# A change to a kernel

A Trainium2 kernel in raw Bass. Each change is traced through the code before it is run; then its result is given, and at the end why.

## The inputs

From the reference program:

~~~python
kernel_name = 'mk_gnn_resnorm_d1_gnn_r8_da2d11'
~~~

The reference program's inputs, by name, type and shape:

~~~text
x: float32 [6250, 128]
src: int32 [100000]
dst: int32 [100000]
L0_gnn_W_msg_1: float32 [128, 128]
L0_gnn_b_msg_1: float32 [128]
L0_gnn_W_msg_2: float32 [128, 128]
L0_gnn_b_msg_2: float32 [128]
L0_gnn_W_msg_3: float32 [128, 128]
L0_gnn_b_msg_3: float32 [128]
L0_gnn_W_att_1: float32 [256, 1]
L0_gnn_b_att_1: float32 [1]
L0_gnn_W_att_2: float32 [256, 1]
L0_gnn_b_att_2: float32 [1]
L0_gnn_W_att_3: float32 [256, 1]
L0_gnn_b_att_3: float32 [1]
L0_gnn_W_c1: float32 [256, 128]
L0_gnn_b_c1: float32 [128]
L0_gnn_W_c2: float32 [128, 128]
L0_gnn_b_c2: float32 [128]
~~~

## The kernel

This version passes the check below. Parts that the changes do not touch are left out, as marked.

~~~python
import concourse.bass as bass
import concourse.mybir as mybir
from contextlib import ExitStack
P = 128
HEADS = 3
WIN = 48
TILES = 2
GROUP = TILES * P
ROW = P + HEADS
CHUNK = 4
COLS = CHUNK * P
DONE = float(1 << 20)
FLT_MAX = 3.4028234663852886e38
EPS = 1e-5
RING = 8
N_EXP = 3
N_WT = 4
N_SUM = 3
N_QW = 2
REGS = 16
def gnn_program(nc, x, src, dst, w_msg, b_msg, w_att, b_att, w_c1, b_c1, w_c2, b_c2, table, out):
    f32, bf16, i32 = mybir.dt.float32, mybir.dt.bfloat16, mybir.dt.int32
    ALU, ACT, AX = mybir.AluOpType, mybir.ActivationFunctionType, mybir.AxisListType.X
    n_nodes = x.shape[0]
    n_edges = src.shape[0]
    n_blocks = -(-n_nodes // P)
    n_cols = n_blocks * P
    n_pad = -(-max(n_cols, n_nodes + WIN) // 32) * 32
    n_chunks = -(-n_blocks // CHUNK)
    n_groups = -(-n_edges // GROUP)
    n_rows = -(-n_groups // P)
    full_groups = n_edges // GROUP
    tail_edges = n_edges - full_groups * GROUP
    def blocks_of(c):
        return min(CHUNK, n_blocks - c * CHUNK)
    def nodes_of(c):
        return min(COLS, n_nodes - c * COLS)
    def block_nodes(i):
        return min(P, n_nodes - i * P)
    def tile_edges(g, h):
        return min(P, n_edges - g * GROUP - h * P)
    ctx = ExitStack()
    with ctx:
        def sb(name, shape, dt=f32):
            return ctx.enter_context(nc.sbuf_tensor(name, shape, dt))
        def sem(name):
            return ctx.enter_context(nc.semaphore(name))
        x_rows = sb("x_rows", [P, n_blocks, P])
        x_t = sb("x_t", [P, n_cols])
        acc = sb("acc", [P, HEADS + 1, n_pad])
        split = sb("split", [3 * HEADS, n_pad], bf16)
# ... lines 52 to 54 left out
        wc1 = sb("wc1", [P, 2, P])
# ... lines 56 to 63 left out
        ident = sb("ident", [P, P])
        ident_bf = sb("ident_bf", [P, P], bf16)
        pick = sb("pick", [3 * HEADS, HEADS, P], bf16)
# ... lines 67 to 71 left out
        eps_col = sb("eps_col", [P, 1])
# ... lines 73 to 82 left out
        WORK = 5400
        work = sb("work", [P, WORK])
        def area(at, *dims):
            n = 1
            for d in dims:
                n *= d
            view = work[:, at:at + n]
            if len(dims) == 2:
                view = view.rearrange("p (a b) -> p a b", a=dims[0])
            if len(dims) == 3:
                view = view.rearrange("p (a b c) -> p a b c", a=dims[0], b=dims[1])
            if len(dims) == 4:
                view = view.rearrange("p (a b c d) -> p a b c d", a=dims[0], b=dims[1], c=dims[2])
            return view, at + n
        bank = [ctx.enter_context(nc.psum_tensor(f"bank{i}", [P, 512], f32)) for i in range(8)]
        def bank_bf(i):
            return bank[i][:, :].bitcast(bf16)
        h1, at = area(0, 2, COLS)
        h2, at = area(at, 2, COLS)
        msg, at = area(at, 2, CHUNK, P)
        rows, at = area(at, 2, CHUNK, ROW)
        src_f, at = area(at, n_rows, GROUP)
# ... lines 105 to 133 left out
        SPLIT_STEPS = 5
        def split_parts(dve, chain, blocks):
            value = per_node[:, blocks, 0:HEADS]
            for j in range(3):
                part = parts[:, blocks, j * HEADS:(j + 1) * HEADS]
                chain(dve.tensor_copy(part, value))
                if j < 2:
                    chain(dve.tensor_tensor(part_rest[:, blocks, :], value, part, ALU.subtract))
                    value = part_rest[:, blocks, :]
        def transpose_parts(pe, to, blocks):
            for i in blocks:
                at = (i - blocks[0]) * P
                last = pe.transpose(to[0:3 * HEADS, at:at + P], parts[:, i, :], ident_bf[:, :])
            return last
        def chained(eng, s):
            count = [0]
            def chain(instruction):
                count[0] += 1
                instruction.then_inc(s, 1)
                eng.wait_ge(s, count[0])
                return count[0]
            return chain
        def column(v):
            return v.rearrange("(p o) -> p o", o=1)
        with nc.Block() as block:
            @block.sync
            def _(sp):
                for c in range(n_chunks):
                    n = nodes_of(c)
                    if n == COLS:
                        to = x_rows[:, c * CHUNK:(c + 1) * CHUNK, :]
                        of = x[c * COLS:(c + 1) * COLS, :].rearrange("(i p) f -> p i f", p=P)
                    else:
                        assert n <= P
                        to, of = x_rows[0:n, c * CHUNK, :], x[c * COLS:n_nodes, :]
                    sp.dma_start(to, of).then_inc(s_x[c], 16)
                sp.wait_ge(s_idz, 2)
                for j, ids in enumerate((src, dst)):
                    r, done = 0, 0
                    for r in range(full_groups // P):
                        sp.dma_start(ids_i[:, j, r, :],
                                      ids[r * P * GROUP:(r + 1) * P * GROUP].rearrange("(p e) -> p e", e=GROUP)
                                      ).then_inc(s_ids, 16)
                        done = (r + 1) * P
                    left = full_groups - done
                    if left:
                        sp.dma_start(ids_i[0:left, j, done // P, :],
                                      ids[done * GROUP:full_groups * GROUP].rearrange("(p e) -> p e", e=GROUP)
                                      ).then_inc(s_ids, 16)
                    if tail_edges:
                        p, r = full_groups % P, full_groups // P
                        sp.dma_start(ids_i[p:p + 1, j, r, 0:tail_edges],
                                      ids[full_groups * GROUP:n_edges].rearrange("(p e) -> p e", p=1)
                                      ).then_inc(s_ids, 16)
                for to, of in ((bc1[:, :], column(b_c1)), (bc2_all[:, :], b_c2.partition_broadcast(P)),
                               (wc1[:, :, :], w_c1.rearrange("(h p) f -> p h f", p=P)), (wc2[:, :], w_c2)):
                    sp.dma_start(to, of).then_inc(s_wu, 16)
                for c in range(n_chunks):
                    n = nodes_of(c)
                    sp.wait_ge(s_row, c + 1)
                    if n == COLS:
                        to = table[c * COLS:(c + 1) * COLS, :].rearrange("(i p) f -> p i f", p=P)
                        of = rows[:, c % 2, :, :]
                    else:
                        to, of = table[c * COLS:n_nodes, :], rows[0:n, c % 2, 0, :]
                    sp.dma_start(to, of).then_inc(s_tab[c % 2], 16)
                for j in range(2):
                    sp.wait_ge(s_tab[j], 16 * len(range(j, n_chunks, 2)))
            @block.scalar
            def _(act):
                for to, of, s in ((w1, w_msg[0], s_wb[0]), (b1, column(b_msg[0]), s_wb[0]),
                                  (w2, w_msg[1], s_wb[1]), (b2, column(b_msg[1]), s_wb[1]),
                                  (w3, w_msg[2], s_wb[2]), (b3_all, b_msg[2].partition_broadcast(P), s_wb[2])):
                    act.dma_start(to[:, :], of).then_inc(s, 16)
                act.wait_ge(s_wb[0], 32)
                for c in range(n_chunks + 4):
                    if c < n_chunks:
                        n = nodes_of(c)
                        act.wait_ge(s_tr, c + 1)
                        act.copy(x_t[:, c * COLS:c * COLS + n], bank[T_BANK][:, 0:n]).then_inc(s_xt, 1)
                    if 1 <= c <= n_chunks:
                        n = nodes_of(c - 1)
                        act.wait_ge(s_l1, c)
                        if c >= 3:
                            act.wait_ge(s_l2, c - 2)
                        act.activation(h1[:, (c - 1) % 2, 0:n], bank[L1_BANK][:, 0:n], ACT.Relu,
                                       bias=b1[:, 0:1]).then_inc(s_h1, 1)
                    if c >= 4:
                        d, n = c - 4, blocks_of(c - 4) * P
                        act.wait_ge(s_pt, d + 1)
                        act.copy(split[:, d * COLS:d * COLS + n],
                                 bank_bf(PARTS_BANK)[0:3 * HEADS, 0:n]).then_inc(s_pc, 1)
            @block.vector
            def _(dve):
                chain = chained(dve, s_cdve)
                dve.memset(eps_col[:, :], EPS)
                dve.memset(split[:, n_cols:n_pad], 0.0)
                dve.memset(x_t[:, n_nodes:n_cols], 0.0)
                chain(dve.memset(per_node[:, :, :], 0.0))
                dve.wait_ge(s_const, 6)
                chain(dve.tensor_copy(ident_bf[:, :], ident[:, :]))
                chain(dve.tensor_copy(columns[:, :], columns_i[:, :]))
                dve.wait_ge(s_wb[1], 32)
                split_chain = chained(dve, s_split)
                for c in range(n_chunks + 1):
                    if c < n_chunks:
                        n = nodes_of(c)
                        dve.wait_ge(s_l2, c + 1)
                        if c >= 2:
                            dve.wait_ge(s_l3, c - 1)
                        dve.tensor_scalar(h2[:, c % 2, 0:n], bank[L2_BANK][:, 0:n], b2[:, 0:1], 0.0,
                                          ALU.add, ALU.max).then_inc(s_h2, 1)
                    if c == 0:
                        dve.wait_ge(s_wb[2], 32)
                        dve.wait_ge(s_wl, 16 * 3 * HEADS)
                        dve.wait_ge(s_wu, 64)
                    if c >= 1:
# ... lines 251 to 259 left out
                        dve.tensor_tensor(per_node[0:m, mine, 0:HEADS], logits[:, :, HEADS:2 * HEADS],
                                          b_logit[0:m, :].unsqueeze(1).to_broadcast([m, nb, HEADS]),
                                          ALU.add).then_inc(s_pq, 1)
                        dve.tensor_tensor(msg[0:m, d % 2, 0:nb, :],
                                          bank[L3_BANK + d % 2][0:m, 0:nb * P].rearrange(
                                              "p (i f) -> p i f", f=P),
                                          b3_all[0:m, :].unsqueeze(1).to_broadcast([m, nb, P]),
                                          ALU.add).then_inc(s_msg, 1)
                        dve.wait_ge(s_tr, d + 1)
                        here = x_rows[0:m, mine, :]
# ... lines 270 to 282 left out
            @block.gpsimd
            def _(pool):
                pool.memset(ids_i[:, 0, :, :], 0).then_inc(s_idz, 1)
                pool.memset(ids_i[:, 1, :, :], int(DONE)).then_inc(s_idz, 1)
                pool.memset(ident[:, :], 0.0).then_inc(s_const, 1)
                pool.memset(pick[:, :, :], 0.0).then_inc(s_const, 1)
                pool.iota(columns_i[:, :], pattern=[[1, WIN]], base=0,
                          channel_multiplier=0).then_inc(s_const, 1)
                pool.wait_ge(s_const, 3)
                pool.affine_select(out=ident[:, :], in_=ident[:, :], compare_op=ALU.not_equal, fill=1.0,
                                   base=0, pattern=[[-1, P]], channel_multiplier=1).then_inc(s_const, 1)
                for part in range(3):
                    pool.affine_select(out=pick[:, :, :], in_=pick[:, :, :], compare_op=ALU.not_equal,
                                       fill=1.0, base=-HEADS * part, pattern=[[-1, HEADS], [0, P]],
                                       channel_multiplier=1).then_inc(s_const, 1)
                    pool.wait_ge(s_const, 5 + part)
                for k in range(HEADS):
                    for h in range(2):
                        pool.dma_start(w_logit[:, h * HEADS + k:h * HEADS + k + 1],
                                       w_att[k][h * P:(h + 1) * P, :]).then_inc(s_wl, 16)
                    pool.dma_start(b_logit[:, k:k + 1], b_att[k].partition_broadcast(P)).then_inc(s_wl, 16)
                step = -(-HEADS * n_pad // n_chunks)
                acc_flat = acc[:, 0:HEADS, :].rearrange("p k n -> p (k n)")
                pool.memset(acc[:, HEADS, n_ids:n_pad], 0.0)
                for c in range(n_chunks):
                    pool.memset(acc_flat[:, c * step:min((c + 1) * step, HEADS * n_pad)], 0.0)
                    nb, m = blocks_of(c), min(nodes_of(c), P)
                    pool.wait_ge(s_msg, c + 1)
                    pool.tensor_scalar_max(rows[0:m, c % 2, 0:nb, 0:P], msg[0:m, c % 2, 0:nb, :],
                                           0.0).then_inc(s_row, 1)
                    if c == n_chunks // 2 + 1:
                        pool.wait_ge(s_idf, 1)
                        pool.memset(acc[:, HEADS, 0:n_ids], 0.0)
            @block.tensor
            def _(pe):
                pe.wait_ge(s_const, 4)
                for s in range(n_chunks + 4):
                    if s < n_chunks:
                        c = s
                        pe.wait_ge(s_x[c], 16)
                        if c >= 1:
                            pe.wait_ge(s_xt, c)
                        for i in range(blocks_of(c)):
                            m = block_nodes(c * CHUNK + i)
                            last = pe.transpose(bank[T_BANK][:, i * P:i * P + m],
                                                x_rows[0:m, c * CHUNK + i, :], ident[0:m, 0:m])
                        last.then_inc(s_tr, 1)
                    if 0 <= s - 1 < n_chunks:
                        c, n = s - 1, nodes_of(s - 1)
                        if c == 0:
                            pe.wait_ge(s_wb[0], 32)
                        pe.wait_ge(s_xt, c + 1)
                        if c >= 1:
                            pe.wait_ge(s_h1, c)
                        pe.matmul(bank[L1_BANK][:, 0:n], w1[:, :], x_t[:, c * COLS:c * COLS + n],
                                  start=True, stop=True).then_inc(s_l1, 1)
                    if 0 <= s - 2 < n_chunks:
                        c, n = s - 2, nodes_of(s - 2)
                        if c == 0:
                            pe.wait_ge(s_wb[1], 32)
                        pe.wait_ge(s_h1, c + 1)
                        if c >= 1:
                            pe.wait_ge(s_h2, c)
                        pe.matmul(bank[L2_BANK][:, 0:n], w2[:, :], h1[:, c % 2, 0:n],
                                  start=True, stop=True).then_inc(s_l2, 1)
                    if 0 <= s - 4 < n_chunks:
                        c = s - 4
                        if c == 0:
                            pe.wait_ge(s_cdve, 2)
                        pe.wait_ge(s_split, SPLIT_STEPS * (c + 1))
                        if c >= 1:
                            pe.wait_ge(s_pc, c)
                        transpose_parts(pe, bank_bf(PARTS_BANK),
                                        range(c * CHUNK, c * CHUNK + blocks_of(c))).then_inc(s_pt, 1)
                    if 0 <= s - 3 < n_chunks:
                        c = s - 3
# ... lines 359 to 364 left out
                        if c >= 2:
                            pe.wait_ge(s_msg, c - 1)
                        for i in range(blocks_of(c)):
                            b = c * CHUNK + i
                            m = block_nodes(b)
                            pe.matmul(bank[L3_BANK + c % 2][0:m, i * P:(i + 1) * P],
# ... lines 371 to 384 left out
        gath, at = area(0, RING * TILES, ROW)
# ... lines 386 to 388 left out
        expo, at = area(at, N_EXP, HEADS + 1, TILES * WIN)
        mask, at = area(at, N_EXP, TILES, WIN)
        wt, at = area(at, N_WT, HEADS + 1, TILES * WIN)
        a_sum, at = area(at, N_WT, TILES, HEADS + 1)
        assert at <= WORK
        s_first = sem("s_first")
        s_prep = sem("s_prep")
        s_ptr = sem("s_ptr")
        s_gath = [sem(f"s_gath{j}") for j in range(RING * TILES)]
# ... lines 398 to 405 left out
        s_last = sem("s_last")
        more_reg = nc.alloc_registers("more")
        nc.br("pass_start")
        with nc.body("pass_start", valid_engines=mybir.ALL_ENGINES):
            with nc.Block() as block:
                def window_registers(eng):
                    regs = {}
                    def window(g):
                        if g % REGS == 0:
                            n = min(REGS, n_groups - g)
                            fresh = [eng.alloc_register(f"win{g + j}") for j in range(n)]
                            eng.load(fresh, win_row[0:1, g:g + n])
                            for j in range(n):
                                regs[g + j] = eng.snap(fresh[j], donate=True, min_val=0, max_val=n_nodes)
                        return regs.pop(g)
                    return window
                @block.gpsimd
                def _(pool):
                    for g in range(n_groups):
                        if g >= RING:
                            pool.wait_ge(s_sum, g - RING + 1)
                        for h in range(TILES):
                            m = tile_edges(g, h)
                            slot = (g % RING) * TILES + h
                            pool.indirect_dma_start(
                                out=gath[0:m, slot, :], out_offset=None, in_=table[:, :],
                                in_offset=bass.IndirectOffsetOnAxis(ap=src_t[0:m, h, g:g + 1], axis=0),
                            ).then_inc(s_gath[slot], 16)
                def rows_landed(eng, g, h):
                    eng.wait_ge(s_gath[(g % RING) * TILES + h], 16 * (g // RING + 1))
                @block.tensor
                def _(pe):
                    pe.wait_ge(s_prep, 3)
                    for h in range(TILES):
                        for r in range(n_rows):
                            last = pe.transpose(bank[h][:, r * P:(r + 1) * P],
                                                dist[:, r, h * P:(h + 1) * P], ident[:, :])
                    last.then_inc(s_ptr, 1)
                    for r in range(n_rows):
                        pe.transpose(bank[2][0:1, r * P:(r + 1) * P], win_col[:, r:r + 1], ident[:, :])
                    pe.wait_ge(s_prep, 6)
                    pe.transpose(bank[3][0:1, 0:P], least[:, :], ident[:, :]).then_inc(s_ptr, 1)
                    pe.wait_ge(s_prep, 9)
                    window = window_registers(pe)
                    def q_window(g):
                        start = window(g)
                        if g >= N_QW:
                            pe.wait_ge(s_exp, g - N_QW + 1)
                        for k in range(HEADS):
                            last = pe.matmul(bank[g % N_QW][:, k * WIN:(k + 1) * WIN], pick[:, k, :],
                                             split[:, bass.ds(start, WIN)], start=True, stop=True)
                        last.then_inc(s_qw, 1)
                    for g in range(N_QW):
                        q_window(g)
                    pe.wait_ge(s_fill, 1)
                    for g in range(n_groups):
                        sums = bank[N_QW + g % N_SUM]
                        tiles = [h for h in range(TILES) if tile_edges(g, h) > 0]
                        pe.wait_ge(s_wt, g + 1)
                        if g >= N_SUM:
                            pe.wait_ge(s_acc, g - N_SUM + 1)
                        for h in tiles:
                            m = tile_edges(g, h)
                            rows_landed(pe, g, h)
                            pe.matmul(sums[:, 0:HEADS * WIN],
                                      gath[0:m, (g % RING) * TILES + h, 0:P],
                                      wt[0:m, g % N_WT, 0:HEADS, h * WIN:(h + 1) * WIN],
                                      start=h == tiles[0], stop=h == tiles[-1])
                        pe.wait_ge(s_as, g + 1)
                        for h in tiles:
                            m = tile_edges(g, h)
                            last = pe.matmul(sums[0:HEADS + 1, HEADS * WIN:(HEADS + 1) * WIN],
                                             a_sum[0:m, g % N_WT, h, :],
                                             wt[0:m, g % N_WT, HEADS, h * WIN:(h + 1) * WIN],
                                             start=h == tiles[0], stop=h == tiles[-1])
                        last.then_inc(s_sum, 1)
                        if g + N_QW < n_groups:
                            q_window(g + N_QW)
                @block.scalar
                def _(act):
                    for g in range(n_groups):
                        act.wait_ge(s_qw, g + 1)
                        if g >= N_EXP:
                            act.wait_ge(s_wt, g - N_EXP + 1)
                        for h in range(TILES):
                            m = tile_edges(g, h)
                            rows_landed(act, g, h)
                            slot = (g % RING) * TILES + h
                            for k in range(HEADS):
                                last = act.activation(expo[0:m, g % N_EXP, k, h * WIN:(h + 1) * WIN],
                                                      bank[g % N_QW][0:m, k * WIN:(k + 1) * WIN], ACT.Exp,
                                                      bias=gath[0:m, slot, P + k:P + k + 1])
                        last.then_inc(s_exp, 1)
                @block.vector
                def _(dve):
# ... lines 501 to 526 left out
                    def masks(g):
                        if g >= N_EXP:
                            dve.wait_ge(s_wt, g - N_EXP + 1)
                        for h in range(TILES):
                            last = dve.tensor_scalar(mask[:, g % N_EXP, h, :], columns[:, :],
                                                     dst_t[:, h, g:g + 1], FLT_MAX, ALU.is_equal, ALU.mult)
                        last.then_inc(s_mask, 1)
                    def add_sums(g):
                        start = window(g)
                        dve.wait_ge(s_sum, g + 1)
                        if g >= 1:
                            dve.wait_ge(s_acc, g)
                        here = acc[:, :, bass.ds(start, WIN)]
                        dve.tensor_tensor(here, here,
                                          bank[N_QW + g % N_SUM][:, 0:(HEADS + 1) * WIN].rearrange(
                                              "p (k w) -> p k w", w=WIN), ALU.add).then_inc(s_acc, 1)
                    masks(0)
                    for g in range(n_groups):
# ... lines 545 to 551 left out
                        dve.scalar_tensor_tensor(wt[:, g % N_WT, :, :], expo[:, g % N_EXP, :, :], 1.0,
                                                 both.unsqueeze(1).to_broadcast([P, HEADS + 1, TILES * WIN]),
                                                 ALU.max, ALU.min).then_inc(s_wt, 1)
                        if g >= 1:
                            add_sums(g - 1)
                        dve.wait_ge(s_wt, g + 1)
                        dve.tensor_reduce(
                            a_sum[:, g % N_WT, :, 0:HEADS].rearrange("p h k -> p k h"),
                            wt[:, g % N_WT, 0:HEADS, :].rearrange("p k (h w) -> p k h w", h=TILES),
                            AX, ALU.add).then_inc(s_as, 1)
                    add_sums(n_groups - 1)
            nc.regs_load(more_reg, more[0:1, 0:1])
            nc.all_engine_barrier(sems_to_clear=range(s_first.num, s_last.num + 1))
            nc.br_cmp(more_reg, 0, on_true="pass_end", on_false="pass_start", comp_op="IS_EQ",
                      engines=mybir.ALL_ENGINES)
        nc.switch_bb("pass_end")
        hidden, at = area(0, 2, COLS)
        y, at = area(at, 3, CHUNK, P)
        res, at = area(at, 3, CHUNK, P)
        stats, at = area(at, 2, CHUNK, 6)
        moments, at = area(at, 2, CHUNK, 2)
        deviation, at = area(at, 2, CHUNK)
        assert at <= WORK
        s_at = sem("s_at")
        s_d3 = sem("s_d3")
        s_pt3 = sem("s_pt3")
        s_pc3 = sem("s_pc3")
        s_bs = sem("s_bs")
        s_sc = sem("s_sc")
        s_01 = sem("s_01")
        s_u1 = sem("s_u1")
        s_hid = sem("s_hid")
        s_u2 = sem("s_u2")
        s_y = sem("s_y")
        s_chain = sem("s_chain")
        s_var = sem("s_var")
        s_dev = sem("s_dev")
        s_res = sem("s_res")
        s_out = [sem(f"s_out{j}") for j in range(3)]
        SCALE_STEPS = 3 + SPLIT_STEPS
        BANK_BLOCKS = 8
        scale_blocks = [range(i, min(i + BANK_BLOCKS, n_blocks)) for i in range(0, n_blocks, BANK_BLOCKS)]
        n_part_banks = len(scale_blocks)
        with nc.Block() as block:
            @block.tensor
            def _(pe):
                for i in range(n_blocks):
                    last = pe.transpose(bank[7][:, i * 4:(i + 1) * 4], acc[0:4, HEADS, i * P:(i + 1) * P],
                                        ident[0:4, 0:4])
                last.then_inc(s_at, 1)
                for b, blocks in enumerate(scale_blocks):
                    pe.wait_ge(s_d3, SCALE_STEPS * (1 if b == 0 else 2))
                    transpose_parts(pe, bank_bf(b), blocks).then_inc(s_pt3, 1)
                pe.wait_ge(s_pc3, n_part_banks)
                def broadcast(c):
                    if c >= 1:
                        pe.wait_ge(s_sc, c)
                    n = nodes_of(c)
                    for k in range(HEADS):
                        last = pe.matmul(bank[k][:, 0:n], pick[:, k, :], split[:, c * COLS:c * COLS + n],
                                         start=True, stop=True)
                    last.then_inc(s_bs, 1)
                def second(c):
                    pe.wait_ge(s_hid, c + 1)
                    if c >= 2:
                        pe.wait_ge(s_y, c - 1)
                    for i in range(blocks_of(c)):
                        m = block_nodes(c * CHUNK + i)
                        last = pe.matmul(bank[5 + c % 2][0:m, i * P:(i + 1) * P],
                                         hidden[:, c % 2, i * P:i * P + m], wc2[:, :], start=True, stop=True)
                    last.then_inc(s_u2, 1)
                broadcast(0)
                for c in range(n_chunks):
                    n = nodes_of(c)
                    cols = slice(c * COLS, c * COLS + n)
                    if c >= 2:
                        pe.wait_ge(s_hid, c - 1)
                    pe.matmul(bank[3 + c % 2][:, 0:n], wc1[:, 0, :], x_t[:, cols], start=True, stop=False)
                    if c + 1 < n_chunks:
                        broadcast(c + 1)
                    pe.wait_ge(s_sc, c + 1)
                    pe.matmul(bank[3 + c % 2][:, 0:n], wc1[:, 1, :], acc[:, 2, cols], start=False, stop=False)
                    pe.wait_ge(s_01, c + 1)
                    pe.matmul(bank[3 + c % 2][:, 0:n], wc1[:, 1, :], acc[:, 0, cols],
                              start=False, stop=True).then_inc(s_u1, 1)
                    if c >= 1:
                        second(c - 1)
                second(n_chunks - 1)
            @block.gpsimd
            def _(pool):
                for c in range(n_chunks):
                    cols = slice(c * COLS, c * COLS + nodes_of(c))
                    pool.wait_ge(s_sc, c + 1)
                    pool.tensor_tensor(acc[:, 0, cols], acc[:, 0, cols], acc[:, 1, cols],
                                       ALU.add).then_inc(s_01, 1)
            @block.scalar
            def _(act):
                for b, blocks in enumerate(scale_blocks):
                    act.wait_ge(s_pt3, b + 1)
                    act.copy(split[:, blocks[0] * P:(blocks[-1] + 1) * P],
                             bank_bf(b)[0:3 * HEADS, 0:len(blocks) * P]).then_inc(s_pc3, 1)
                def deviations(c):
                    m, nb = min(nodes_of(c), P), blocks_of(c)
                    act.wait_ge(s_var, c + 1)
                    act.activation(deviation[0:m, c % 2, 0:nb], moments[0:m, c % 2, 0:nb, 1], ACT.Sqrt,
                                   bias=eps_col[0:m, 0:1]).then_inc(s_dev, 1)
                for c in range(n_chunks):
                    n = nodes_of(c)
                    act.wait_ge(s_u1, c + 1)
                    if c >= 2:
                        act.wait_ge(s_u2, c - 1)
                    act.activation(hidden[:, c % 2, 0:n], bank[3 + c % 2][:, 0:n], ACT.Relu,
                                   bias=bc1[:, 0:1]).then_inc(s_hid, 1)
                    if c >= 1:
                        deviations(c - 1)
                deviations(n_chunks - 1)
            @block.vector
            def _(dve):
                chain = chained(dve, s_d3)
                dve.wait_ge(s_at, 1)
                for blocks in (slice(0, BANK_BLOCKS), slice(BANK_BLOCKS, n_blocks)):
                    some = per_node[:, blocks, :]
                    n = blocks.stop - blocks.start
                    chain(dve.tensor_scalar_max(some, bank[7][:, blocks.start * 4:blocks.stop * 4].rearrange(
                        "p (i j) -> p i j", j=4), 1.0))
                    chain(dve.reciprocal(some, some))
                    chain(dve.scalar_tensor_tensor(
                        some[:, :, 0:HEADS], some[:, :, 0:HEADS], 1.0 / HEADS,
                        some[:, :, HEADS:HEADS + 1].to_broadcast([P, n, HEADS]), ALU.mult, ALU.mult))
                    split_parts(dve, chain, blocks)
                chain = chained(dve, s_chain)
                def scale(c):
                    cols = slice(c * COLS, c * COLS + nodes_of(c))
                    dve.wait_ge(s_bs, c + 1)
                    for k in range(HEADS):
                        last = dve.tensor_tensor(acc[:, k, cols], acc[:, k, cols],
                                                 bank[k][:, 0:nodes_of(c)], ALU.mult)
                    last.then_inc(s_sc, 1)
                def moments_of(c):
                    m, nb = min(nodes_of(c), P), blocks_of(c)
                    dve.wait_ge(s_u2, c + 1)
                    if c >= 3:
                        dve.wait_ge(s_res, c - 2)
                    dve.tensor_tensor(y[0:m, c % 3, 0:nb, :],
                                      bank[5 + c % 2][0:m, 0:nb * P].rearrange("p (i f) -> p i f", f=P),
                                      x_rows[0:m, c * CHUNK:c * CHUNK + nb, :], ALU.add).then_inc(s_y, 1)
                    dve.wait_ge(s_y, c + 1)
                    for i in range(nb):
                        last = dve.bn_stats(stats[0:m, c % 2, i, :], y[0:m, c % 3, i, :])
                    chain(last)
                    for i in range(nb):
                        last = dve.bn_aggr(moments[0:m, c % 2, i, :], stats[0:m, c % 2, i, :])
                    last.then_inc(s_var, 1)
                def normalise(c):
                    m, nb = min(nodes_of(c), P), blocks_of(c)
                    dve.wait_ge(s_dev, c + 1)
                    chain(dve.reciprocal(deviation[0:m, c % 2, 0:nb], deviation[0:m, c % 2, 0:nb]))
                    if c >= 3:
                        dve.wait_ge(s_out[c % 3], 16 * (c // 3))
                    for i in range(nb):
                        last = dve.tensor_scalar(res[0:m, c % 3, i, :], y[0:m, c % 3, i, :],
                                                 moments[0:m, c % 2, i, 0:1], deviation[0:m, c % 2, i:i + 1],
                                                 ALU.subtract, ALU.mult)
                    last.then_inc(s_res, 1)
                scale(0)
                for c in range(n_chunks + 2):
                    if c + 1 < n_chunks:
                        scale(c + 1)
                    if 0 <= c - 1 < n_chunks:
                        moments_of(c - 1)
                    if 0 <= c - 2 < n_chunks:
                        normalise(c - 2)
            @block.sync
            def _(sp):
                for c in range(n_chunks):
                    n = nodes_of(c)
                    sp.wait_ge(s_res, c + 1)
                    if n == COLS:
                        to = out[c * COLS:(c + 1) * COLS, :].rearrange("(i p) f -> p i f", p=P)
                        of = res[:, c % 3, :, :]
                    else:
                        to, of = out[c * COLS:n_nodes, :], res[0:n, c % 3, 0, :]
                    sp.dma_start(to, of).then_inc(s_out[c % 3], 16)
                for j in range(3):
                    sp.wait_ge(s_out[j], 16 * len(range(j, n_chunks, 3)))
_INS = ["x", "src", "dst",
        "L0_gnn_W_msg_1", "L0_gnn_W_msg_2", "L0_gnn_W_msg_3", "L0_gnn_b_msg_1", "L0_gnn_b_msg_2", "L0_gnn_b_msg_3",
        "L0_gnn_W_att_1", "L0_gnn_W_att_2", "L0_gnn_W_att_3", "L0_gnn_b_att_1", "L0_gnn_b_att_2", "L0_gnn_b_att_3",
        "L0_gnn_W_c1", "L0_gnn_b_c1", "L0_gnn_W_c2", "L0_gnn_b_c2"]
def kernel(**inputs):
# ... lines 742 to 746 left out
    for name in _INS:
        v = np.ascontiguousarray(inputs[name])
        arrays[f"in_{name}"] = v
        a[name.replace("L0_gnn_", "")] = nc.dram_tensor(
            f"in_{name}", v.shape, mybir.dt.from_np(v.dtype), kind="ExternalInput").ap()
    n, d = inputs["x"].shape
    table = nc.dram_tensor("message_table", (n, ROW), mybir.dt.float32, kind="Internal").ap()
    out = nc.dram_tensor("out", (n, d), mybir.dt.float32, kind="ExternalOutput").ap()
# ... lines 755 to 760 left out
~~~

## The check

Each version is built for the chip and then run in the instruction-level simulator with its race detector on. The run must end, and the outputs must be finite and agree with the reference within bounds. A version can fail by a data race, a semaphore race, a deadlock, NaN or inf, wrong values, a read of memory that it has not written, or a refusal by the build. The simulator fills memory that was never written with NaN and refuses most reads of bytes that still belong to an earlier tile.

## Change 1, to the kernel above

~~~diff
--- before.py
+++ after.py
@@ -206,7 +206,7 @@
                                   (w3, w_msg[2], s_wb[2]), (b3_all, b_msg[2].partition_broadcast(P), s_wb[2])):
                     act.dma_start(to[:, :], of).then_inc(s, 16)
                 act.wait_ge(s_wb[0], 32)
-                for c in range(n_chunks + 4):
+                for c in range(n_chunks + 5):
                     if c < n_chunks:
                         n = nodes_of(c)
                         act.wait_ge(s_tr, c + 1)
@@ -218,8 +218,8 @@
                             act.wait_ge(s_l2, c - 2)
                         act.activation(h1[:, (c - 1) % 2, 0:n], bank[L1_BANK][:, 0:n], ACT.Relu,
                                        bias=b1[:, 0:1]).then_inc(s_h1, 1)
-                    if c >= 4:
-                        d, n = c - 4, blocks_of(c - 4) * P
+                    if c >= 5:
+                        d, n = c - 5, blocks_of(c - 5) * P
                         act.wait_ge(s_pt, d + 1)
                         act.copy(split[:, d * COLS:d * COLS + n],
                                  bank_bf(PARTS_BANK)[0:3 * HEADS, 0:n]).then_inc(s_pc, 1)
@@ -316,7 +316,7 @@
             @block.tensor
             def _(pe):
                 pe.wait_ge(s_const, 4)
-                for s in range(n_chunks + 4):
+                for s in range(n_chunks + 5):
                     if s < n_chunks:
                         c = s
                         pe.wait_ge(s_x[c], 16)
@@ -345,8 +345,8 @@
                             pe.wait_ge(s_h2, c)
                         pe.matmul(bank[L2_BANK][:, 0:n], w2[:, :], h1[:, c % 2, 0:n],
                                   start=True, stop=True).then_inc(s_l2, 1)
-                    if 0 <= s - 4 < n_chunks:
-                        c = s - 4
+                    if 0 <= s - 5 < n_chunks:
+                        c = s - 5
                         if c == 0:
                             pe.wait_ge(s_cdve, 2)
                         pe.wait_ge(s_split, SPLIT_STEPS * (c + 1))
@@ -431,6 +431,10 @@
                                 out=gath[0:m, slot, :], out_offset=None, in_=table[:, :],
                                 in_offset=bass.IndirectOffsetOnAxis(ap=src_t[0:m, h, g:g + 1], axis=0),
                             ).then_inc(s_gath[slot], 16)
+                    for j in range(RING * TILES):
+                        pool.wait_ge(s_gath[j], 16 * sum(
+                            (g % RING) * TILES + h == j for g in range(n_groups) for h in range(TILES)
+                            if tile_edges(g, h) > 0))
                 def rows_landed(eng, g, h):
                     eng.wait_ge(s_gath[(g % RING) * TILES + h], 16 * (g // RING + 1))
                 @block.tensor
@@ -561,79 +565,109 @@
                             AX, ALU.add).then_inc(s_as, 1)
                     add_sums(n_groups - 1)
             nc.regs_load(more_reg, more[0:1, 0:1])
+            nc.br_cmp(more_reg, 0, on_true="pass_end", on_false="pass_again", comp_op="IS_EQ",
+                      engines=mybir.ALL_ENGINES)
+        with nc.body("pass_again", valid_engines=mybir.ALL_ENGINES):
+            nc.gpsimd.dma_reset(range(s_first.num, s_last.num + 1))
             nc.all_engine_barrier(sems_to_clear=range(s_first.num, s_last.num + 1))
-            nc.br_cmp(more_reg, 0, on_true="pass_end", on_false="pass_start", comp_op="IS_EQ",
-                      engines=mybir.ALL_ENGINES)
+            nc.br("pass_start")
         nc.switch_bb("pass_end")
         hidden, at = area(0, 2, COLS)
         y, at = area(at, 3, CHUNK, P)
         res, at = area(at, 3, CHUNK, P)
-        stats, at = area(at, 2, CHUNK, 6)
-        moments, at = area(at, 2, CHUNK, 2)
-        deviation, at = area(at, 2, CHUNK)
+        square, at = area(at, CHUNK, P)
+        total, at = area(at, 3, CHUNK)
+        less_mean, at = area(at, 3, CHUNK)
+        spread, at = area(at, 3, CHUNK)
+        deviation, at = area(at, 3, CHUNK)
+        shift, at = area(at, 3, CHUNK)
         assert at <= WORK
+        BANK_BLOCKS = 8
+        SCALE_STEPS = 3 + SPLIT_STEPS
+        stretches = [range(0, CHUNK), range(CHUNK, CHUNK + BANK_BLOCKS), range(CHUNK + BANK_BLOCKS, n_blocks)]
+        loads = [(n, stretch[i:i + BANK_BLOCKS]) for n, stretch in enumerate(stretches)
+                 for i in range(0, len(stretch), BANK_BLOCKS)]
+        SUMS_BANK, LOAD_BANKS = 7, (5, 6)
+        HEAD_BANKS, U1_BANKS, U2_BANKS = (0, 1, 2), (3, 4), (5, 6)
         s_at = sem("s_at")
         s_d3 = sem("s_d3")
         s_pt3 = sem("s_pt3")
         s_pc3 = sem("s_pc3")
         s_bs = sem("s_bs")
         s_sc = sem("s_sc")
-        s_01 = sem("s_01")
+        s_hs = sem("s_hs")
         s_u1 = sem("s_u1")
         s_hid = sem("s_hid")
         s_u2 = sem("s_u2")
         s_y = sem("s_y")
-        s_chain = sem("s_chain")
-        s_var = sem("s_var")
+        s_mean = sem("s_mean")
+        s_sq = sem("s_sq")
         s_dev = sem("s_dev")
+        s_rec = sem("s_rec")
+        s_sh = sem("s_sh")
         s_res = sem("s_res")
         s_out = [sem(f"s_out{j}") for j in range(3)]
-        SCALE_STEPS = 3 + SPLIT_STEPS
-        BANK_BLOCKS = 8
-        scale_blocks = [range(i, min(i + BANK_BLOCKS, n_blocks)) for i in range(0, n_blocks, BANK_BLOCKS)]
-        n_part_banks = len(scale_blocks)
         with nc.Block() as block:
             @block.tensor
             def _(pe):
-                for i in range(n_blocks):
-                    last = pe.transpose(bank[7][:, i * 4:(i + 1) * 4], acc[0:4, HEADS, i * P:(i + 1) * P],
-                                        ident[0:4, 0:4])
-                last.then_inc(s_at, 1)
-                for b, blocks in enumerate(scale_blocks):
-                    pe.wait_ge(s_d3, SCALE_STEPS * (1 if b == 0 else 2))
-                    transpose_parts(pe, bank_bf(b), blocks).then_inc(s_pt3, 1)
-                pe.wait_ge(s_pc3, n_part_banks)
+                def sums(n):
+                    for i in stretches[n]:
+                        last = pe.transpose(bank[SUMS_BANK][:, i * 4:(i + 1) * 4],
+                                            acc[0:4, HEADS, i * P:(i + 1) * P], ident[0:4, 0:4])
+                    last.then_inc(s_at, 1)
+                def scales(b):
+                    n, blocks = loads[b]
+                    pe.wait_ge(s_d3, SCALE_STEPS * (n + 1))
+                    if b >= 2:
+                        pe.wait_ge(s_pc3, b - 1)
+                    transpose_parts(pe, bank_bf(LOAD_BANKS[b % 2]), blocks).then_inc(s_pt3, 1)
                 def broadcast(c):
                     if c >= 1:
                         pe.wait_ge(s_sc, c)
+                    pe.wait_ge(s_pc3, 1 + next(b for b, (_, blocks) in enumerate(loads)
+                                               if c * CHUNK + blocks_of(c) - 1 in blocks))
                     n = nodes_of(c)
                     for k in range(HEADS):
-                        last = pe.matmul(bank[k][:, 0:n], pick[:, k, :], split[:, c * COLS:c * COLS + n],
-                                         start=True, stop=True)
+                        last = pe.matmul(bank[HEAD_BANKS[k]][:, 0:n], pick[:, k, :],
+                                         split[:, c * COLS:c * COLS + n], start=True, stop=True)
                     last.then_inc(s_bs, 1)
+                def first_of_x(c):
+                    n = nodes_of(c)
+                    if c >= 2:
+                        pe.wait_ge(s_hid, c - 1)
+                    pe.matmul(bank[U1_BANKS[c % 2]][:, 0:n], wc1[:, 0, :], x_t[:, c * COLS:c * COLS + n],
+                              start=True, stop=False)
+                def first_of_neighbours(c):
+                    n = nodes_of(c)
+                    pe.wait_ge(s_hs, 2 * (c + 1))
+                    pe.matmul(bank[U1_BANKS[c % 2]][:, 0:n], wc1[:, 1, :], acc[:, 0, c * COLS:c * COLS + n],
+                              start=False, stop=True).then_inc(s_u1, 1)
                 def second(c):
                     pe.wait_ge(s_hid, c + 1)
-                    if c >= 2:
+                    if c < 2:
+                        pe.wait_ge(s_pc3, len(loads))
+                    else:
                         pe.wait_ge(s_y, c - 1)
                     for i in range(blocks_of(c)):
                         m = block_nodes(c * CHUNK + i)
-                        last = pe.matmul(bank[5 + c % 2][0:m, i * P:(i + 1) * P],
+                        last = pe.matmul(bank[U2_BANKS[c % 2]][0:m, i * P:(i + 1) * P],
                                          hidden[:, c % 2, i * P:i * P + m], wc2[:, :], start=True, stop=True)
                     last.then_inc(s_u2, 1)
+                sums(0)
+                sums(1)
+                first_of_x(0)
+                scales(0)
                 broadcast(0)
+                sums(2)
+                scales(1)
                 for c in range(n_chunks):
-                    n = nodes_of(c)
-                    cols = slice(c * COLS, c * COLS + n)
-                    if c >= 2:
-                        pe.wait_ge(s_hid, c - 1)
-                    pe.matmul(bank[3 + c % 2][:, 0:n], wc1[:, 0, :], x_t[:, cols], start=True, stop=False)
                     if c + 1 < n_chunks:
                         broadcast(c + 1)
-                    pe.wait_ge(s_sc, c + 1)
-                    pe.matmul(bank[3 + c % 2][:, 0:n], wc1[:, 1, :], acc[:, 2, cols], start=False, stop=False)
-                    pe.wait_ge(s_01, c + 1)
-                    pe.matmul(bank[3 + c % 2][:, 0:n], wc1[:, 1, :], acc[:, 0, cols],
-                              start=False, stop=True).then_inc(s_u1, 1)
+                        first_of_x(c + 1)
+                    if c == 0:
+                        for b in range(2, len(loads)):
+                            scales(b)
+                    first_of_neighbours(c)
                     if c >= 1:
                         second(c - 1)
                 second(n_chunks - 1)
@@ -642,85 +676,115 @@
                 for c in range(n_chunks):
                     cols = slice(c * COLS, c * COLS + nodes_of(c))
                     pool.wait_ge(s_sc, c + 1)
-                    pool.tensor_tensor(acc[:, 0, cols], acc[:, 0, cols], acc[:, 1, cols],
-                                       ALU.add).then_inc(s_01, 1)
+                    for k in range(1, HEADS):
+                        if k > 1:
+                            pool.wait_ge(s_hs, 2 * c + k - 1)
+                        pool.tensor_tensor(acc[:, 0, cols], acc[:, 0, cols], acc[:, k, cols],
+                                           ALU.add).then_inc(s_hs, 1)
             @block.scalar
             def _(act):
-                for b, blocks in enumerate(scale_blocks):
+                def copy_scales(b):
+                    _, blocks = loads[b]
                     act.wait_ge(s_pt3, b + 1)
                     act.copy(split[:, blocks[0] * P:(blocks[-1] + 1) * P],
-                             bank_bf(b)[0:3 * HEADS, 0:len(blocks) * P]).then_inc(s_pc3, 1)
-                def deviations(c):
-                    m, nb = min(nodes_of(c), P), blocks_of(c)
-                    act.wait_ge(s_var, c + 1)
-                    act.activation(deviation[0:m, c % 2, 0:nb], moments[0:m, c % 2, 0:nb, 1], ACT.Sqrt,
-                                   bias=eps_col[0:m, 0:1]).then_inc(s_dev, 1)
-                for c in range(n_chunks):
+                             bank_bf(LOAD_BANKS[b % 2])[0:3 * HEADS, 0:len(blocks) * P]).then_inc(s_pc3, 1)
+                def relu(c):
                     n = nodes_of(c)
                     act.wait_ge(s_u1, c + 1)
                     if c >= 2:
                         act.wait_ge(s_u2, c - 1)
-                    act.activation(hidden[:, c % 2, 0:n], bank[3 + c % 2][:, 0:n], ACT.Relu,
+                    act.activation(hidden[:, c % 2, 0:n], bank[U1_BANKS[c % 2]][:, 0:n], ACT.Relu,
                                    bias=bc1[:, 0:1]).then_inc(s_hid, 1)
+                def deviations(c):
+                    m, nb = min(nodes_of(c), P), blocks_of(c)
+                    act.wait_ge(s_mean, c + 1)
                     if c >= 1:
+                        act.wait_ge(s_sq, c)
+                    for i in range(nb):
+                        last = act.activation(square[0:m, i, :], y[0:m, c % 3, i, :], ACT.Square,
+                                              bias=less_mean[0:m, c % 3, i:i + 1],
+                                              accum_out=spread[0:m, c % 3, i:i + 1])
+                    last.then_inc(s_sq, 1)
+                    act.wait_ge(s_sq, c + 1)
+                    act.activation(deviation[0:m, c % 3, 0:nb], spread[0:m, c % 3, 0:nb], ACT.Sqrt,
+                                   bias=eps_col[0:m, 0:1], scale=1.0 / P).then_inc(s_dev, 1)
+                def normalise(c):
+                    m, nb = min(nodes_of(c), P), blocks_of(c)
+                    act.wait_ge(s_sh, c + 1)
+                    if c >= 3:
+                        act.wait_ge(s_out[c % 3], 16 * (c // 3))
+                    for i in range(nb):
+                        last = act.activation(res[0:m, c % 3, i, :], y[0:m, c % 3, i, :], ACT.Identity,
+                                              bias=shift[0:m, c % 3, i:i + 1],
+                                              scale=deviation[0:m, c % 3, i:i + 1])
+                    last.then_inc(s_res, 1)
+                copy_scales(0)
+                copy_scales(1)
+                for b in range(2, len(loads)):
+                    copy_scales(b)
+                for c in range(n_chunks + 2):
+                    if c < n_chunks:
+                        relu(c)
+                    if 0 <= c - 1 < n_chunks:
                         deviations(c - 1)
-                deviations(n_chunks - 1)
+                    if 0 <= c - 2 < n_chunks:
+                        normalise(c - 2)
             @block.vector
             def _(dve):
                 chain = chained(dve, s_d3)
-                dve.wait_ge(s_at, 1)
-                for blocks in (slice(0, BANK_BLOCKS), slice(BANK_BLOCKS, n_blocks)):
+                def scales(n):
+                    blocks = slice(stretches[n].start, stretches[n].stop)
                     some = per_node[:, blocks, :]
-                    n = blocks.stop - blocks.start
-                    chain(dve.tensor_scalar_max(some, bank[7][:, blocks.start * 4:blocks.stop * 4].rearrange(
-                        "p (i j) -> p i j", j=4), 1.0))
+                    dve.wait_ge(s_at, n + 1)
+                    chain(dve.tensor_scalar_max(
+                        some, bank[SUMS_BANK][:, blocks.start * 4:blocks.stop * 4].rearrange(
+                            "p (i j) -> p i j", j=4), 1.0))
                     chain(dve.reciprocal(some, some))
                     chain(dve.scalar_tensor_tensor(
                         some[:, :, 0:HEADS], some[:, :, 0:HEADS], 1.0 / HEADS,
-                        some[:, :, HEADS:HEADS + 1].to_broadcast([P, n, HEADS]), ALU.mult, ALU.mult))
+                        some[:, :, HEADS:HEADS + 1].to_broadcast([P, len(stretches[n]), HEADS]),
+                        ALU.mult, ALU.mult))
                     split_parts(dve, chain, blocks)
-                chain = chained(dve, s_chain)
                 def scale(c):
                     cols = slice(c * COLS, c * COLS + nodes_of(c))
                     dve.wait_ge(s_bs, c + 1)
                     for k in range(HEADS):
                         last = dve.tensor_tensor(acc[:, k, cols], acc[:, k, cols],
-                                                 bank[k][:, 0:nodes_of(c)], ALU.mult)
+                                                 bank[HEAD_BANKS[k]][:, 0:nodes_of(c)], ALU.mult)
                     last.then_inc(s_sc, 1)
-                def moments_of(c):
+                def residual(c):
                     m, nb = min(nodes_of(c), P), blocks_of(c)
                     dve.wait_ge(s_u2, c + 1)
                     if c >= 3:
                         dve.wait_ge(s_res, c - 2)
-                    dve.tensor_tensor(y[0:m, c % 3, 0:nb, :],
-                                      bank[5 + c % 2][0:m, 0:nb * P].rearrange("p (i f) -> p i f", f=P),
-                                      x_rows[0:m, c * CHUNK:c * CHUNK + nb, :], ALU.add).then_inc(s_y, 1)
+                    for i in range(nb):
+                        last = dve.scalar_tensor_tensor(
+                            y[0:m, c % 3, i, :], bank[U2_BANKS[c % 2]][0:m, i * P:(i + 1) * P], 0.0,
+                            x_rows[0:m, c * CHUNK + i, :], ALU.add, ALU.add,
+                            accum_out=total[0:m, c % 3, i:i + 1])
+                    last.then_inc(s_y, 1)
                     dve.wait_ge(s_y, c + 1)
-                    for i in range(nb):
-                        last = dve.bn_stats(stats[0:m, c % 2, i, :], y[0:m, c % 3, i, :])
-                    chain(last)
-                    for i in range(nb):
-                        last = dve.bn_aggr(moments[0:m, c % 2, i, :], stats[0:m, c % 2, i, :])
-                    last.then_inc(s_var, 1)
-                def normalise(c):
+                    dve.tensor_scalar(less_mean[0:m, c % 3, 0:nb], total[0:m, c % 3, 0:nb], -1.0 / P, None,
+                                      ALU.mult).then_inc(s_mean, 1)
+                def factors(c):
                     m, nb = min(nodes_of(c), P), blocks_of(c)
                     dve.wait_ge(s_dev, c + 1)
-                    chain(dve.reciprocal(deviation[0:m, c % 2, 0:nb], deviation[0:m, c % 2, 0:nb]))
-                    if c >= 3:
-                        dve.wait_ge(s_out[c % 3], 16 * (c // 3))
-                    for i in range(nb):
-                        last = dve.tensor_scalar(res[0:m, c % 3, i, :], y[0:m, c % 3, i, :],
-                                                 moments[0:m, c % 2, i, 0:1], deviation[0:m, c % 2, i:i + 1],
-                                                 ALU.subtract, ALU.mult)
-                    last.then_inc(s_res, 1)
+                    dve.reciprocal(deviation[0:m, c % 3, 0:nb],
+                                   deviation[0:m, c % 3, 0:nb]).then_inc(s_rec, 1)
+                    dve.wait_ge(s_rec, c + 1)
+                    dve.tensor_tensor(shift[0:m, c % 3, 0:nb], less_mean[0:m, c % 3, 0:nb],
+                                      deviation[0:m, c % 3, 0:nb], ALU.mult).then_inc(s_sh, 1)
+                scales(0)
+                scales(1)
                 scale(0)
+                scales(2)
                 for c in range(n_chunks + 2):
                     if c + 1 < n_chunks:
                         scale(c + 1)
                     if 0 <= c - 1 < n_chunks:
-                        moments_of(c - 1)
+                        residual(c - 1)
                     if 0 <= c - 2 < n_chunks:
-                        normalise(c - 2)
+                        factors(c - 2)
             @block.sync
             def _(sp):
                 for c in range(n_chunks):
~~~

### Trace

1. The diff in order.
- Phase 1: the ACT and PE loops go to `n_chunks + 5`. The parts transpose and the `split` copy move from lag 4 to lag 5 (`s_pt`, `s_pc`, PARTS_BANK).
- Pass: Pool ends with waits on every `s_gath[j]`.
- Branch: the `br_cmp` precedes the barrier. A new body `pass_again` holds `dma_reset`, the clearing barrier and the branch back.
- Last phase, areas: `square`, `total`, `less_mean`, `spread`, `deviation`, `shift` replace `stats` and `moments`. Semaphores `s_hs`, `s_mean`, `s_sq`, `s_rec`, `s_sh` are new.
- Last phase, PE: the sums are split over three stretches in bank 7. Scale loads alternate banks 5 and 6.
- Last phase, Pool: all three heads are added into `acc[:, 0]`.
- Last phase, ACT and DVE: ACT takes the variance and the normalising, DVE the residual and the factors.

2. Phase 1 lag. At s=5 PE does c=0, and ACT at c=5 does d=0 after `wait_ge(s_pt, 1)`. At s=6 PE waits `s_pc >= 1`, given by ACT iteration 5. The last trip is s=n_chunks+4, giving c=n_chunks-1 on both engines. PE's L1 part at s needs `s_xt >= s`, from ACT iteration s-1, which needs only `s_pt >= s-5`, from PE iteration s-1. No cycle forms.

3. Pool's new waits. Slot j receives one DMA per g with g % 8 == j // 2, each worth 16, and the sum counts exactly those with `tile_edges > 0`. The total is reached, not exceeded. Each gather DMA has therefore landed before the Block ends.

4. Does leaving to `pass_end` without the removed barrier lose an order? `regs_load` reads `more` right after the Block in both versions, so the Block end orders the engines. The `pass_end` semaphores are allocated after `s_last` and are not the uncleared ones. On the way back the barrier still clears the range, after `dma_reset`. What `dma_reset` does in detail the Trainium skill does not say; the printed waits leave no gather DMA pending.

5. Space. `hidden` 1024, `y` to 2560, `res` to 4096, `square` to 4608, then five times 12 gives 4668 <= 5400. Closed by `assert at <= WORK`.

6. Load counts. `scales(n)` on DVE makes 3 + 5 = 8 increments, equal to `SCALE_STEPS`. Load 0 (blocks 0..3) waits 8, load 1 (4..11) waits 16, later loads wait 24. For b=2, `s_pc3 >= 1` frees bank 5. `broadcast(0)` needs `s_pc3 >= 1`. `broadcast(1)` ends at block 7, in load 1, and needs 2. `broadcast(2)` ends at block 11 and needs 2. `broadcast(3)` ends at 15, in load 2, and needs 3. Each matches the copy that writes those columns of `split`.

7. Deadlock at the start. PE: `sums(0)`, `sums(1)`, `first_of_x(0)`, `scales(0)`, `broadcast(0)`, `sums(2)`, `scales(1)`. DVE: `scales(0)`, `scales(1)`, `scale(0)`, `scales(2)`. `s_at` reaches 2 without any DVE work, `scale(0)` needs `s_bs >= 1`, and `scales(2)` needs `s_at >= 3`, which PE gives after `broadcast(0)`. PE at c=0 does `broadcast(1)` with `s_sc >= 1`, then the remaining loads with `s_d3 >= 24`. All are met.

8. Banks 3 to 6 and 0 to 2. `first_of_x(c)` for c>=2 waits `s_hid >= c-1`, so relu(c-2) has read that bank. It opens the group and the neighbours matmul, with start=False, adds in the same bank; nothing else starts there between. `second(0)` and `second(1)` wait for all scale copies, so banks 5 and 6 are free; later ones wait `s_y >= c-1`. Banks 0..2 are guarded by `s_sc >= c`.

9. Bank 7. PE writes `bank[SUMS_BANK][:, i * 4:(i + 1) * 4]`. `sums(0)` covers columns 0..15 on 128 partitions and its last transpose makes `s_at` 1. PE goes directly to `sums(1)`, columns 16..47 of the same bank, with no wait between. DVE waits `s_at >= 1` and then reads `bank[SUMS_BANK][:, 0:16]`. Is anything ordering that read against the eight transposes of `sums(1)`? PE waits for no DVE semaphore until `scales(0)`, which is after `sums(1)` and `first_of_x(0)`; DVE waits only for 1. Nothing orders them. The bytes are disjoint, but the Trainium skill's PSUM page states that two engines on one bank × quadrant at once collide even at disjoint columns, and that guarding must be by bank.

10. The same at `sums(2)`. PE has then waited `s_d3 >= 8` and `s_pc3 >= 1`, which follow DVE's `scales(0)` only. DVE's `scales(1)` reads columns 16..47 of bank 7 once `s_at >= 2`. PE writes columns 48 onward in that time. This pair is unordered as well. The removed code made all sums first, with a single `s_at` increment, and DVE read afterwards, so it had neither overlap.

11. Pool additions. For c=0: k=1 makes `s_hs` 1, k=2 waits 1 and makes 2, and PE waits `2 * (c + 1)` = 2. For c=1 the values are 3, 3, 4, 4. Operands are SBUF only, legal for GpSimd.

12. Residual and variance. `y` = bank + 0.0 + `x_rows` has one PSUM and one SBUF input, legal on DVE; `total` is written by its `accum_out`. `less_mean` = -total/128 after `s_y`. ACT squares `y + less_mean` into `spread`, waits `s_sq >= c+1`, then takes sqrt(spread/128 + eps). DVE inverts it, and `shift` = -mean·rstd. ACT gives y·rstd + shift. The algebra agrees with the old normalising.

13. Ring of 3. `residual(3)` waits `s_res >= 1`, so normalise(0) has finished with `y`, `deviation`, `shift` and slot 0. ACT's deviations(3) follows through `s_mean >= 4`. normalise(3) waits `s_out[0] >= 16`. `square` is reused only after `s_sq >= c`.

14. Steady deadlock check. DVE at c=4, `residual(3)`, needs normalise(0), which ACT does at c=2 after `s_sh >= 1` from DVE's c=2. Relu(2) needs `s_hs` 6, hence scale(2), from DVE c=1. It proceeds.

15. Weighing. The arithmetic, counts and queue orders hold. Bank 7 is touched by PE writes and DVE reads with no edge in two places, the first being `sums(1)` against DVE's first `scales(0)` read. The missing order is certain from the code; whether the checker counts distinct columns of a bank is the remaining doubt. The forecast is a PSUM bank conflict at bank 7.

Verdict before the run: it fails with a data race (chance of passing: 42 in 100).

### Result

The version failed with a data race.

~~~text
PsumBankConflict: PSUM bank conflict (core 0): DVE READ(bank7) and the earlier PE WRITE(bank7) both use PSUM bank 7, partitions 0-31, and nothing orders them: the earlier instruction is PE instruction #2992 and engine DVE is only synchronized with PE instructions through #2984.
Prior Instruction I-20697 :  PE Matmult out=[dt.float32@bank7_set+44:[[512, 128], [1, 4]]] in=[dt.float32@ident_set:[[128, 4], [1, 4]], dt.float32@acc_set+20320:[[25216, 4], [1, 128]]] start_tensor_calc=True stop_tensor_calc=True is_transpose=True tile_size=(32, 128) tile_position=(0, 0)  update:S[s_at]++1
Current Instruction I-21267 : DVE TensorScalarPtr wait:S[s_at]>=1 out=[dt.float32@per_node_set:[[196, 128], [1, 16]]] in=[dt.float32@bank7_set:[[512, 128], [1, 16]], 1] op0=AluOpType.max reverse0=False op1=AluOpType.bypass reverse1=False apply_transpose=False is_tensor_scalar_addr=False is_scalar_tensor_tensor=False is_tensor_tensor_scan=False negate_second_output=False  update:S[s_d3]++1
~~~

## Trying a fix

Steps 9 and 10 found it: PE #2992 writes columns 44 to 47, the last of `sums(1)`; DVE's 16-column read covers only #2984, the end of `sums(0)`. Neighbouring stretches need different banks: bank 6 for stretch 1 also closes step 10's pair, without new waits.

~~~diff
--- before.py
+++ after.py
@@ -588,5 +588,5 @@
         loads = [(n, stretch[i:i + BANK_BLOCKS]) for n, stretch in enumerate(stretches)
                  for i in range(0, len(stretch), BANK_BLOCKS)]
-        SUMS_BANK, LOAD_BANKS = 7, (5, 6)
+        SUMS_BANKS, LOAD_BANKS = (7, 6, 7), (5, 6)
         HEAD_BANKS, U1_BANKS, U2_BANKS = (0, 1, 2), (3, 4), (5, 6)
         s_at = sem("s_at")
@@ -613,5 +613,5 @@
                 def sums(n):
                     for i in stretches[n]:
-                        last = pe.transpose(bank[SUMS_BANK][:, i * 4:(i + 1) * 4],
+                        last = pe.transpose(bank[SUMS_BANKS[n]][:, i * 4:(i + 1) * 4],
                                             acc[0:4, HEADS, i * P:(i + 1) * P], ident[0:4, 0:4])
                     last.then_inc(s_at, 1)
@@ -738,5 +738,5 @@
                     dve.wait_ge(s_at, n + 1)
                     chain(dve.tensor_scalar_max(
-                        some, bank[SUMS_BANK][:, blocks.start * 4:blocks.stop * 4].rearrange(
+                        some, bank[SUMS_BANKS[n]][:, blocks.start * 4:blocks.stop * 4].rearrange(
                             "p (i j) -> p i j", j=4), 1.0))
                     chain(dve.reciprocal(some, some))
~~~

`sums(1)` then shares no bank with DVE's first read. `sums(2)` returns to bank 7 after PE has waited for `s_d3 >= 8`, which follows that read. Bank 6 is rewritten by `scales(1)` only after `s_d3 >= 16`, which follows DVE's second read. No count, wait or space total changes, so no deadlock is added. What remains is a later fault in the new variance path, such as the meaning of `accum_out`; that looks less likely than a pass. Chance of passing: 85 in 100.

The patched version passed the check.

The run reported no conflict; the patched version was not run on a chip. The patch cures the fault and adds no wait: `sums(1)` still need not wait for DVE. A wait of PE for DVE's read would also have ordered the pair, so different banks are a choice and not a need. Phase 1's bank numbers and lines 501 to 526 of the pass are left out, so that nothing there still uses bank 6 when `sums(1)` starts rests on the check. "DVE's 16-column read covers only #2984" is wrong: the wait reaches through #2984, and the read takes the results of all four transposes of `sums(0)`.

## Why change 1 failed

The deciding rule is the Trainium skill's PSUM page's: order engines by bank and quadrant, because disjoint columns still collide. Before the change, one `s_at` increment after all the sums kept DVE's reads behind every PE write to the bank.

The fault can also strike on a chip: the page reports status 1004, and readers that collide mostly get wrong data. How often this pair would overlap in time was not measured.

The trace in hindsight. Step 9 decided it. Step 10's second pair, `sums(2)` against DVE's `scales(1)` read, was not reported; the code supports it, and the patched version lacks it, with banks 7 and 6. Step 1 is false in listing `deviation` among the areas that replace `stats` and `moments`: it was there before, with two slots, and now has three. Step 2 is false in "which needs only `s_pt >= s-5`": the `x_t` copy in that ACT iteration itself waits `s_tr >= s`, and the last parts wait before it is `s_pt >= s-6`. No cycle follows from the right values. Step 4 takes for granted that a Block end orders the engines. The result settles step 15's doubt: the checker objects to distinct columns of one bank.

To carry over. When a PSUM producer is split into stages with one semaphore count each, check whether the next stage writes the same bank and quadrant while the other engine reads the previous stage, with nothing that orders the two. Disjoint columns give no protection; another bank, another quadrant or a wait does.
